# A change to a kernel

A Trainium2 kernel in raw Bass. Each change is traced through the code before it is run; then its result is given, and at the end why.

## The inputs

The reference program's inputs, by name, type and shape:

~~~text
x: float32 [8, 256, 256]
ctx_1024: float32 [8, 256, 256]
mask_BxSxS2_ik1: int32 [8, 256, 256]
L0_xattn_Wq: float32 [256, 256]
L0_xattn_bq: float32 [256]
L0_xattn_Wk: float32 [256, 256]
L0_xattn_bk: float32 [256]
L0_xattn_Wv: float32 [256, 256]
L0_xattn_bv: float32 [256]
L0_xattn_Wo: float32 [256, 256]
L0_xattn_bo: float32 [256]
L0_ffn_router_W: float32 [256, 8]
L0_ffn_router_b: float32 [8]
L0_ffn_W1: float32 [8, 256, 1024]
L0_ffn_b1: float32 [8, 1024]
L0_ffn_W2: float32 [8, 1024, 256]
L0_ffn_b2: float32 [8, 256]
L1_xattn_w_q: float32 [1024, 256]
L1_xattn_w_k: float32 [1024, 256]
L1_xattn_w_v: float32 [1024, 256]
L1_xattn_w_o: float32 [256, 1024]
L1_ffn_gate_w: float32 [8, 256]
L1_ffn_w1: float32 [8, 1024, 256]
L1_ffn_w2: float32 [8, 256, 1024]
L1_ffn_w3: float32 [8, 1024, 256]
L2_ffn_CB: float32 [256, 256]
L2_ffn_SCB: float32 [256]
L2_ffn_bias: float32 [256]
L3_xattn_Wq: float32 [256, 256]
L3_xattn_bq: float32 [256]
L3_xattn_Wk: float32 [256, 256]
L3_xattn_bk: float32 [256]
L3_xattn_Wv: float32 [256, 256]
L3_xattn_bv: float32 [256]
L3_ffn_w1: float32 [1024, 256]
L3_ffn_conv_w: float32 [1024, 1, 3]
L3_ffn_conv_b: float32 [1024]
L3_ffn_w2: float32 [256, 1024]
~~~

## The kernel

This version passes the check below. Parts that the changes do not touch are left out, as marked.

~~~python
from contextlib import ExitStack, contextmanager
import concourse.bass as bass
from concourse import mybir
F32 = mybir.dt.float32
F32R = mybir.dt.float32r
BF16 = mybir.dt.bfloat16
I32 = mybir.dt.int32
U32 = mybir.dt.uint32
ALU = mybir.AluOpType
ACT = mybir.ActivationFunctionType
AX = mybir.AxisListType
P = 128
B, S, D = 8, 256, 256
DK = D // P
TT = B * S // P
TB = S // P
# ... lines 17 to 140 left out
def attention0(nc, top, x, xt, io, consts):
# ... lines 142 to 147 left out
    with top.stage() as ctx:
# ... lines 149 to 169 left out
        (weights, ctx_in0, ctx_in1, mask_in, ones_set, q_proj, k_proj, v_proj, hi_done, rest_done, mid_done, lo_done,
         stacked, v_out, neg_ready, s_ready, max_done, mt_ready, mhi_done, mrest_done, mmid_done, mlo_done,
         mrow_landed, st_ready, exp_done, pv_done, o_out, l_ready, recip_done, norm_done, wo_ready, resid_done) = (
             top.semaphore("a0_" + n) for n in (
# ... lines 174 to 176 left out
                 "exp_done", "pv_done", "o_out", "l_ready", "recip_done", "norm_done", "wo_ready", "resid_done"))
# ... lines 178 to 186 left out
        def _(sp):
# ... lines 188 to 212 left out
            def feed(b, s, half, last):
                if not last:
# ... lines 215 to 232 left out
        def _(pe):
# ... lines 234 to 276 left out
            def weigh(b, s):
                pe.wait_ge(mrow_landed, (b + 1) * 48 + 16)
                pe.wait_ge(v_out, b + 1)
                for u in range(U + 1):
# ... lines 281 to 293 left out
                    if u > 0:
# ... lines 295 to 297 left out
                        if m == U // 2:
                            pe.wait_ge(resid_done, b + 1)
# ... lines 300 to 316 left out
            def batch(b, s, half, last):
                if not last:
                    project(b + 1, 1 - s, half + s, b * 2 + 1)
                weigh(b, s)
                if not last:
                    scores(b + 1, 1 - s, b)
                pe.wait_ge(v_out, b + 1 if last else b + 2)
                pe.wait_ge(lo_done, b * 2 + 2 if last else b * 2 + 4)
                spread_sums(b)
                if not last:
# ... lines 327 to 333 left out
        def _(act):
# ... lines 335 to 352 left out
            def batch(b, s, half, last):
                if not last:
# ... lines 355 to 361 left out
                if not last:
# ... lines 363 to 367 left out
        def _(dve):
            dve.sem_inc(neg_ready, 1)
            dve.sem_inc(norm_done, 1)
            dve.sem_inc(resid_done, 1)
# ... lines 372 to 410 left out
            def batch(b, s, half, last):
                if not last:
# ... lines 413 to 419 left out
                if not last:
# ... lines 421 to 430 left out
                if not last:
# ... lines 432 to 434 left out
                dve.tensor_tensor(xs, ps[:, 5, :].rearrange("p (t d) -> p t d", t=TB), xs, ALU.add
                                  ).then_inc(resid_done, 1)
# ... lines 437 to 440 left out
def attention1(nc, top, x, xt, io, consts):
# ... lines 442 to 446 left out
    with top.stage() as ctx:
# ... lines 448 to 467 left out
        (wq_in, wk_in, wv_in, wo_in, wq_high, wk_high, wv_high, wo_high, wq_split, wk_split, wv_split, wo_split,
         pads_set, ctx_in0, ctx_in1, src_high, src_split, q_proj, k_proj, v_proj, q_high, k_high, q_low, k_low,
         v_out, s_ready, max_done, bias_done, exp_done, recip_done, diag_done, t_ready, t_out0, t_out1, pv_done,
         o_high, o_low, wo_ready, resid_done) = (
             top.semaphore("a1_" + n) for n in (
# ... lines 473 to 476 left out
                 "pv_done", "o_high", "o_low", "wo_ready", "resid_done"))
# ... lines 478 to 489 left out
        def upto(pair, n, each=1, of=1):
            return pair * (2 * U // of * each) + (n + 1) * each
# ... lines 492 to 508 left out
        def _(pe):
# ... lines 510 to 528 left out
            def output(pair, m):
# ... lines 530 to 533 left out
                if m % U == 0:
                    pe.wait_ge(resid_done, 1 + upto(pair, m // U - 1, 1, U))
# ... lines 536 to 540 left out
            def turn(pair, u):
# ... lines 542 to 587 left out
            def step(pair, n):
                for behind, work in ((VALUE, values), (TURN, turn), (SCORE, scores), (OUT, output), (0, project)):
# ... lines 590 to 659 left out
        def _(dve):
            dve.sem_inc(resid_done, 1)
# ... lines 662 to 679 left out
            def residual(pair, u):
                dve.wait_ge(wo_ready, 12 + upto(pair, u))
                xs = x[:, bass.ds(pair * (2 * TB) + u // U * TB, TB), :]
                dve.tensor_tensor(xs, ps[:, OB, :].rearrange("p (t d) -> p t d", t=TB), xs, ALU.add
                                  ).then_inc(resid_done, 1)
# ... lines 685 to 722 left out
            def step(pair, n):
# ... lines 724 to 732 left out
                if is_unit(n - OUT) and (n - OUT) % U == U - 1:
                    residual(pair, n - OUT)
# ... lines 735 to 772 left out
def gates0(nc, top, logits, hot, weight, io):
    with top.stage() as ctx:
# ... lines 775 to 779 left out
        loaded, chain, shifted, exped = (top.semaphore("g0_" + n) for n in (
# ... lines 781 to 810 left out
def gates1(nc, top, logits, hot1, hot2, r1, r2, io):
    with top.stage() as ctx:
# ... lines 813 to 818 left out
        loaded, chain, shifted, exped = (top.semaphore("g1_" + n) for n in (
# ... lines 820 to 866 left out
def dispatch(nc, top, tag, xn, hots, dest, table, NT, xs, io, consts, ys=None):
    with top.stage() as ctx:
# ... lines 869 to 871 left out
        zeros, thr, index = sb("zeros", [P, D]), sb("thr", [P, TT]), sb("index", [P, NT])
# ... lines 873 to 882 left out
        loaded, chain, counted, zeroed, zero_set = (top.semaphore(tag + n) for n in (
# ... lines 884 to 887 left out
        def _(sp):
            sp.dma_start(thr[:, :], io["thr"]).then_inc(loaded, 16)
            sp.dma_start(index[:, :], io["index"][:, 0:NT]).then_inc(loaded, 16)
# ... lines 891 to 895 left out
        def _(dve):
# ... lines 897 to 935 left out
            step(dve.tensor_tensor(past[:, :, :], u[:, :].unsqueeze(1).to_broadcast([P, NT, E]),
                                   index[:, :].unsqueeze(2).to_broadcast([P, NT, E]), ALU.is_le))
# ... lines 938 to 956 left out
def expert_tiles(nc, top, tag, xs, ys, table, NT, io, consts, gated):
# ... lines 958 to 960 left out
    with top.stage() as ctx:
# ... lines 962 to 974 left out
        py = ctx.enter_context(nc.psum_tensor(tag + "py", [P, 2, 512], F32))
# ... lines 976 to 1010 left out
        def _(pe):
# ... lines 1012 to 1015 left out
            def turn(i, s, half):
# ... lines 1017 to 1021 left out
            def multiply(i, s, half, last=False):
# ... lines 1023 to 1034 left out
                if not last:
                    turn(i + 1, 1 - s, half + s)
# ... lines 1037 to 1046 left out
            turn(0, 0, 0)
# ... lines 1048 to 1052 left out
            multiply(NT - 1, (NT - 1) % 2, (NT - 1) // 2, last=True)
        @block.scalar
        def _(act):
# ... lines 1056 to 1063 left out
            def gate(i, s, half, last=False):
# ... lines 1065 to 1077 left out
                if not last:
# ... lines 1079 to 1090 left out
            gate(NT - 1, (NT - 1) % 2, (NT - 1) // 2, last=True)
# ... lines 1092 to 1145 left out
def linear_attention(nc, top, x, xt, io):
    with top.stage() as ctx:
# ... lines 1148 to 1152 left out
        loaded0, loaded1, copied, kv_ready, kv_out, o_ready, resid_done = (
            top.semaphore("a2_" + n) for n in (
                "loaded0", "loaded1", "copied", "kv_ready", "kv_out", "o_ready", "resid_done"))
# ... lines 1156 to 1170 left out
        def _(pe):
            pe.sem_inc(o_ready, 2)
            pe.sem_inc(kv_ready, 1)
            with pe.Fori(0, B // 2) as pair:
                for s, sem in enumerate((loaded0, loaded1)):
# ... lines 1176 to 1185 left out
                    pe.wait_ge(resid_done, b + 1)
# ... lines 1187 to 1201 left out
        def _(dve):
            dve.sem_inc(resid_done, 2)
            with dve.Fori(0, B // 2) as pair:
                for s in range(2):
# ... lines 1206 to 1208 left out
                    dve.tensor_tensor(xs, po[:, s, :, :], xs, ALU.add).then_inc(resid_done, 1)
def scaled_linear(nc, top, x, xt, io):
    with top.stage() as ctx:
# ... lines 1212 to 1217 left out
        loaded, scaled, copied, o_ready, o1_done, o2_done, resid_done = (
            top.semaphore("f2_" + n) for n in (
                "loaded", "scaled", "copied", "o_ready", "o1_done", "o2_done", "resid_done"))
# ... lines 1221 to 1247 left out
        def _(dve):
# ... lines 1249 to 1252 left out
            with dve.Fori(0, B // 2) as pair:
                for s in range(2):
# ... lines 1255 to 1260 left out
                    dve.wait_ge(resid_done, b)
# ... lines 1262 to 1265 left out
                    dve.tensor_tensor(xs, o2[:, s, :, :], xs, ALU.add).then_inc(resid_done, 1)
def attention3(nc, top, x, xt, io, consts):
    with top.stage() as ctx:
# ... lines 1269 to 1280 left out
        (weights, ctx_loaded, q_proj, k_proj, v_proj, q_out, k_out, v_out, s_ready, max_done, shift_done,
         exp_done, t_ready, t_out, l_done, o_ready, resid_done) = (
            top.semaphore("a3_" + n) for n in (
                "weights", "ctx_loaded", "q_proj", "k_proj", "v_proj", "q_out", "k_out", "v_out", "s_ready",
                "max_done", "shift_done", "exp_done", "t_ready", "t_out", "l_done", "o_ready", "resid_done"))
# ... lines 1286 to 1297 left out
        def _(pe):
            pe.wait_ge(weights, 16 * 6)
            with pe.Fori(0, B) as b:
# ... lines 1301 to 1337 left out
                pe.wait_ge(resid_done, 2 * b)
# ... lines 1339 to 1361 left out
        def _(dve):
            dve.wait_ge(weights, 16 * 6)
            with dve.Fori(0, B) as b:
# ... lines 1365 to 1373 left out
                dve.wait_ge(resid_done, 2 * b)
# ... lines 1375 to 1380 left out
                for q in range(TB):
                    xs = x[:, b * TB + q, :]
                    dve.scalar_tensor_tensor(out=xs, in0=po[:, q, :], scalar=rl[:, q:q + 1], in1=xs,
                                             op0=ALU.mult, op1=ALU.add).then_inc(resid_done, 1)
def bit_ffn(nc, top, x, ident, io, consts, out):
    BANKS = 3
    with top.stage() as ctx:
# ... lines 1388 to 1411 left out
        (w1_in, w2_in, conv_in, asum_done, sum_ready, wchain, w1_ready, w2_near, w2_ready, pads_set, magic_set,
         stats_done, comb, rooted, xn_done, prep, q1_done, q2_done, x_turned, x_high, x_low, h_ready, y0_done, y1_done,
         y2_done, silu_done, s_turned, red_done, s1_done, sq_done, q_turned, sqT_out, o_ready, resid_done, stored) = (
             top.semaphore("f3_" + n) for n in (
# ... lines 1416 to 1418 left out
                 "red_done", "s1_done", "sq_done", "q_turned", "sqT_out", "o_ready", "resid_done", "stored"))
# ... lines 1420 to 1430 left out
        def upto(pair, i, of=1):
            return pair * (2 * of) + (i + 1)
        @block.sync
        def _(sp):
# ... lines 1435 to 1440 left out
            with sp.Fori(0, B) as b:
                sp.wait_ge(resid_done, 2 * b + 2)
# ... lines 1443 to 1445 left out
        @block.vector
        def _(dve):
            dve.memset(magic[:, :], MAGIC).then_inc(magic_set, 1)
            for i, part in enumerate((xh, xl)):
                for end in (0, S + 1):
                    dve.tensor_scalar(part[:, :, :, end:end + 1],
                                      consts["ones"][:, 0:2 * DK].rearrange("p (s k) -> p s k", k=DK).unsqueeze(3),
                                      0.0, None, ALU.mult).then_inc(pads_set, 1)
            for t in range(TT):
                dve.bn_stats(stats[:, t, :], x[:, t, :]).then_inc(stats_done, 1)
            dve.wait_ge(stats_done, TT)
            step = chained(dve, comb)
            step(dve.tensor_tensor(total[:, :], stats[:, :, 1], stats[:, :, 4], ALU.add))
            step(dve.tensor_tensor(diff[:, :], stats[:, :, 1], stats[:, :, 4], ALU.subtract))
            step(dve.tensor_tensor(m2[:, :], stats[:, :, 2], stats[:, :, 5], ALU.add))
            step(dve.tensor_scalar(mean[:, :], total[:, :], 0.5, None, ALU.mult))
            step(dve.tensor_tensor(diff2[:, :], diff[:, :], diff[:, :], ALU.mult))
            step(dve.scalar_tensor_tensor(out=var[:, :], in0=diff2[:, :], scalar=D / 4.0, in1=m2[:, :],
                                          op0=ALU.mult, op1=ALU.add))
            step(dve.tensor_scalar(vareps[:, :], var[:, :], 1.0 / D, EPS, ALU.mult, ALU.add))
            for n, (w, w_in) in enumerate(((w1, w1_in), (w2, w2_in))):
                dve.wait_ge(w_in, 16)
                dve.tensor_reduce(asum[:, n:n + 1], w[:, :], AX.X, ALU.add, apply_absolute_value=True
                                  ).then_inc(asum_done, 1)
            dve.wait_ge(rooted, 1)
            step(dve.reciprocal(guess[:, :], root[:, :]))
            step(dve.tensor_tensor(total[:, :], guess[:, :], guess[:, :], ALU.mult))
            step(dve.tensor_tensor(diff[:, :], total[:, :], vareps[:, :], ALU.mult))
            step(dve.tensor_scalar(total[:, :], diff[:, :], -0.5, 1.5, ALU.mult, ALU.add))
            step(dve.tensor_tensor(rstd[:, :], guess[:, :], total[:, :], ALU.mult))
            dve.wait_ge(sum_ready, 1)
            step = chained(dve, wchain)
            step(dve.tensor_scalar(unit[:, :], po[:, 0:2], 1.0 / (D * F), 1e-5, ALU.mult, ALU.max))
            step(dve.reciprocal(scale[:, :], unit[:, :]))
            step(dve.tensor_scalar(wa[:, :], w1[:, :], scale[:, 0:1], -1.0, ALU.mult, ALU.max))
            step(dve.tensor_scalar(w1[:, :], wa[:, :], 1.0, MAGIC, ALU.min, ALU.add))
            dve.wait_ge(conv_in, 32)
            step(dve.tensor_scalar(cwu[:, :, :], cw[:, :, :], unit[:, 0:1], None, ALU.mult))
            def norm(pair, b, t):
                row = pair * (2 * TB) + (b * TB + t)
                if b >= 1:
                    dve.wait_ge(q1_done, upto(pair, 2 * b - 1, 2))
                dve.tensor_scalar(xn[:, t, :], x[:, row, :], mean[:, bass.ds(row, 1)], rstd[:, bass.ds(row, 1)],
                                  ALU.subtract, ALU.mult).then_inc(xn_done, 1)
            def token_scale(pair, b, k):
                if k == 0:
                    dve.wait_ge(xn_done, upto(pair, 2 * b + 1, 2))
                    ins = dve.tensor_reduce(amax[:, :], xn[:, :, :], AX.X, ALU.max, apply_absolute_value=True)
                else:
                    dve.wait_ge(prep, upto(pair, 5 * b + k - 1, 5))
                if k == 1:
                    ins = dve.tensor_scalar(amaxc[:, :], amax[:, :], 1e-5, None, ALU.max)
                if k == 2:
                    ins = dve.reciprocal(rec[:, :], amaxc[:, :])
                if k == 3:
                    ins = dve.tensor_scalar(qs[:, :], rec[:, :], 127.0, None, ALU.mult)
                if k == 4:
                    ins = dve.tensor_scalar(qr[:, :], amaxc[:, :], 1.0 / 127.0, None, ALU.mult)
                ins.then_inc(prep, 1)
            def unrounded(pair, b, t):
                dve.wait_ge(q1_done, upto(pair, 2 * b + t, 2))
                if b >= 1:
                    dve.wait_ge(x_turned, upto(pair, b - 1))
                dve.wait_ge(prep, upto(pair, 5 * b + 4, 5))
                dve.tensor_scalar(q2[:, t, :], q1[:, t, :], MAGIC, qr[:, t:t + 1], ALU.subtract, ALU.mult
                                  ).then_inc(q2_done, 1)
            def low_part(pair, b):
                dve.wait_ge(x_high, upto(pair, b))
                dve.tensor_tensor(xl[:, b % 2, :, 1:S + 1], px[:, :, :], xh[:, b % 2, :, 1:S + 1], ALU.subtract
                                  ).then_inc(x_low, 1)
            def first_tap(pair, b, f):
                dve.wait_ge(y0_done, upto(pair, FT * b + f, FT))
                dve.scalar_tensor_tensor(out=y[:, f, :], in0=ph[:, f % BANKS, 0:S], scalar=cwu[:, f, 0:1],
                                         in1=y[:, f, :], op0=ALU.mult, op1=ALU.add).then_inc(y1_done, 1)
            def last_tap(pair, b, f):
                dve.wait_ge(y1_done, upto(pair, FT * b + f, FT))
                dve.scalar_tensor_tensor(out=y[:, f, :], in0=ph[:, f % BANKS, 2:S + 2], scalar=cwu[:, f, 2:3],
                                         in1=y[:, f, :], op0=ALU.mult, op1=ALU.add).then_inc(y2_done, 1)
            def tile_scale(pair, b, t, k):
                i = TB * b + t
# ... lines 1526 to 1533 stand in the diff
                dve.wait_ge(red_done, upto(pair, 5 * i + k - 1, 5 * TB))
                if k == 1:
                    dve.tensor_scalar(saxc[:, c], sax[:, c], 1e-5, None, ALU.max).then_inc(red_done, 1)
                if k == 2:
                    dve.reciprocal(srec[:, c], saxc[:, c]).then_inc(red_done, 1)
# ... lines 1539 to 1544 stand in the diff
                    if i >= TB:
                        dve.wait_ge(sq_done, upto(pair, i - TB, TB))
                    dve.tensor_scalar(s1[:, t, :], pn[:, :], sqs[:, c], MAGIC, ALU.mult, ALU.add).then_inc(s1_done, 1)
            def residual(pair, b, t):
                xs = x[:, pair * (2 * TB) + (b * TB + t), :]
                dve.wait_ge(o_ready, upto(pair, TB * b + t, TB))
                if t == 0:
                    dve.wait_ge(red_done, upto(pair, 5 * (TB * b + 1) + 4, 5 * TB))
                dve.scalar_tensor_tensor(out=xs, in0=po[:, 0:D], scalar=sqr[:, t:t + 1], in1=xs,
                                         op0=ALU.mult, op1=ALU.add).then_inc(resid_done, 1)
            def step(pair, n):
                new, turn, hid, end, last = (is_batch(n - i) for i in range(5))
                for place in range(2 * FT + 2):
                    if turn and place < TB:
                        unrounded(pair, n - 1, place)
                    if end and 3 <= place < 9:
                        tile_scale(pair, n - 3, 0, place - 3)
                    if hid and place < 2 * FT:
# ... lines 1563 to 1573 stand in the diff
            every_step(dve, step)
        @block.scalar
        def _(act):
            act.wait_ge(comb, 7)
            act.activation(root[:, :], vareps[:, :], ACT.Sqrt).then_inc(rooted, 1)
            act.wait_ge(wchain, 4)
            act.activation(w1q[:, :, :].rearrange("p a b -> p (a b)"), w1[:, :], ACT.Copy, bias=-MAGIC
                           ).then_inc(w1_ready, 1)
            act.wait_ge(magic_set, 1)
            def rounded(pair, b):
                for t in range(TB):
                    act.wait_ge(prep, upto(pair, 5 * b + 3, 5))
                    if b >= 1:
                        act.wait_ge(q2_done, upto(pair, 2 * b - 1, 2))
                    act.activation(q1[:, t, :], xn[:, t, :], ACT.Identity, bias=magic[:, 0:1], scale=qs[:, t:t + 1]
                                   ).then_inc(q1_done, 1)
            def high_part(pair, b):
                act.wait_ge(x_turned, upto(pair, b))
                if b >= 2:
                    act.wait_ge(h_ready, upto(pair, FT * (b - 1) - 1, FT))
                act.activation(xh[:, b % 2, :, 1:S + 1], px[:, :, :], ACT.Copy).then_inc(x_high, 1)
            def middle_tap(pair, b, f):
                i = FT * b + f
                act.wait_ge(h_ready, upto(pair, i, FT))
                if i == 0:
                    act.wait_ge(wchain, 5)
                if b >= 1:
                    act.wait_ge(silu_done, upto(pair, 2 * (b - 1) + f // 4, 2))
                act.activation(y[:, f, :], ph[:, f % BANKS, 1:S + 1], ACT.Identity, bias=cb[:, f:f + 1],
                               scale=cwu[:, f, 1:2]).then_inc(y0_done, 1)
            def silu(pair, b, half):
                fs = slice(4 * half, 4 * half + 4)
                act.wait_ge(y2_done, upto(pair, FT * b + 4 * half + 3, FT))
                if b >= 2:
                    act.wait_ge(s_turned, upto(pair, TB * (b - 1) - 1, TB))
                act.activation(sT[:, b % 2, fs, :], y[:, fs, :], ACT.Silu).then_inc(silu_done, 1)
            def turned_back(pair, b, t):
                i = TB * b + t
                act.wait_ge(q_turned, upto(pair, i, TB))
                if i >= TB:
                    act.wait_ge(o_ready, upto(pair, i - TB, TB))
                act.activation(sqT[:, t, :, :], pb[:, :, :], ACT.Copy).then_inc(sqT_out, 1)
# ... lines 1616 to 1626 stand in the diff
                    if end and f == 7:
                        turned_back(pair, n - 3, 0)
                if new:
                    rounded(pair, n)
            every_step(act, step)
        @block.gpsimd
        def _(pool):
            pool.wait_ge(wchain, 2)
            pool.tensor_scalar(wb[:, :], w2[:, :], scale[:, 1:2], -1.0, ALU.mult, ALU.max).then_inc(w2_near, 1)
            pool.wait_ge(w2_near, 1)
            pool.tensor_scalar(w2[:, :], wb[:, :], 1.0, MAGIC, ALU.min, ALU.add).then_inc(w2_near, 1)
            pool.wait_ge(w2_near, 2)
            pool.tensor_scalar(w2q[:, :, :].rearrange("p a b -> p (a b)"), w2[:, :], MAGIC, None, ALU.subtract
                               ).then_inc(w2_ready, 1)
            pool.wait_ge(magic_set, 1)
            def whole(pair, b, t):
                i = TB * b + t
                pool.wait_ge(s1_done, upto(pair, i, TB))
                if i >= TB:
                    pool.wait_ge(q_turned, upto(pair, i - TB, TB))
                pool.tensor_tensor(sq[:, t, :], s1[:, t, :], magic[:, 0:1].to_broadcast([P, F]), ALU.subtract
                                   ).then_inc(sq_done, 1)
            def step(pair, n):
                for t in range(TB):
                    if is_batch(n - 3):
                        whole(pair, n - 3, t)
            every_step(pool, step)
        @block.tensor
        def _(pe):
            pe.wait_ge(asum_done, 2)
            pe.matmul(po[:, 0:2], consts["ones"][:, :], asum[:, :], start=True, stop=True).then_inc(sum_ready, 1)
            def turn_tokens(pair, b):
                pe.wait_ge(q2_done, upto(pair, 2 * b + 1, 2))
                if b >= 1:
                    pe.wait_ge(x_low, upto(pair, b - 1))
                for k in range(DK):
                    for t in range(TB):
                        mm = pe.transpose(px[:, k, t * P:(t + 1) * P], q2[:, t, k * P:(k + 1) * P], ident[:, :])
                mm.then_inc(x_turned, 1)
            def hidden(pair, b, f):
                if f == 0:
                    pe.wait_ge(x_low, upto(pair, b))
                    if b == 0:
                        pe.wait_ge(w1_ready, 1)
                        pe.wait_ge(pads_set, 4)
                before = f - BANKS if f >= BANKS else (6, 7, 5)[f] - FT
                if FT * b + before >= 0:
                    pe.wait_ge(y2_done, upto(pair, FT * b + before, FT))
                for i, (part, k) in enumerate((part, k) for part in (xh, xl) for k in range(DK)):
                    mm = pe.matmul(ph[:, f % BANKS, 0:S + 2], w1q[:, k, f * P:(f + 1) * P], part[:, b % 2, k, :],
                                   start=(i == 0), stop=(i == 2 * DK - 1))
                mm.then_inc(h_ready, 1)
            def turn_silu(pair, b, t):
                i = TB * b + t
                if t == 0:
                    pe.wait_ge(silu_done, upto(pair, 2 * b + 1, 2))
                if i >= 1:
                    pe.wait_ge(s1_done, upto(pair, i - 1, TB))
                for f in range(FT):
                    mm = pe.transpose(pn[:, f * P:(f + 1) * P], sT[:, b % 2, f, t * P:(t + 1) * P], ident[:, :])
                mm.then_inc(s_turned, 1)
            def turn_back(pair, b, t):
                i = TB * b + t
                pe.wait_ge(sq_done, upto(pair, i, TB))
                if i >= 1:
                    pe.wait_ge(sqT_out, upto(pair, i - 1, TB))
                for f in range(FT):
                    mm = pe.transpose(pb[:, f, :], sq[:, t, f * P:(f + 1) * P], consts["identb"][:, :])
                mm.then_inc(q_turned, 1)
            def product(pair, b, t):
                i = TB * b + t
                pe.wait_ge(sqT_out, upto(pair, i, TB))
                if i >= 1:
                    pe.wait_ge(resid_done, upto(pair, i - 1, TB))
                else:
                    pe.wait_ge(w2_ready, 1)
                for f in range(FT):
                    mm = pe.matmul(po[:, 0:D], sqT[:, t, f, :], w2q[:, f, :], start=(f == 0), stop=(f == FT - 1))
                mm.then_inc(o_ready, 1)
# ... lines 1706 to 1724 stand in the diff
        def sb(name, shape, dt=F32):
            return top.enter_context(nc.sbuf_tensor(name, shape, dt))
        x, xt = sb("x", [P, TT, D]), sb("xt", [P, DK, B * S])
        logits, hot1, hot2 = (sb(n, [P, TT, E]) for n in ("logits", "hot1", "hot2"))
        share1, share2 = sb("share1", [P, TT]), sb("share2", [P, TT])
        dest = sb("dest", [P, 2, TT], U32)
        NT0, NT1 = TT + E - 1, 2 * TT + E - 1
        table = sb("table", [1, NT1 + 2], I32)
        xs0, ys0 = (nc.dram_tensor(n, (NT0 * P, D), F32).ap() for n in ("sorted_x0", "sorted_y0"))
        xs1, ys1 = (nc.dram_tensor(n, (NT1 * P, D), F32).ap() for n in ("sorted_x1", "sorted_y1"))
        rw0, rw1 = sb("rw0", [P, DK, E]), sb("rw1", [P, DK, E])
        ident, identb = sb("ident", [P, P]), sb("identb", [P, P], BF16)
        ones = sb("ones", [P, P])
        trif, tri = sb("trif", [P, 2, P]), sb("tri", [P, 2, P], BF16)
        x_loaded, consts_loaded, consts_made = (top.enter_context(nc.semaphore(n)) for n in (
            "x_loaded", "consts_loaded", "consts_made"))
        stages = Stages(nc)
        consts = {"ident": ident, "identb": identb, "ones": ones, "tri": tri}
        with nc.Block() as block:
            @block.sync
            def _(sp):
                sp.dma_start(ident[:, :], io["ident"]).then_inc(consts_loaded, 16)
                sp.dma_start(trif[:, :, :], io["tri"].rearrange("t p n -> p t n")).then_inc(consts_loaded, 16)
                sp.dma_start(rw0[:, :, :], io["f0_rw"].rearrange("(k p) e -> p k e", p=P)).then_inc(consts_loaded, 16)
                sp.dma_start(rw1[:, :, :], io["f1_rw"].rearrange("(k p) e -> p k e", p=P)).then_inc(consts_loaded, 16)
                sp.dma_start(x[:, :, :], io["x"].rearrange("b (t p) d -> p (b t) d", p=P)).then_inc(x_loaded, 16)
                sp.wait_ge(consts_loaded, 64)
                sp.wait_ge(x_loaded, 16)
            @block.vector
            def _(dve):
                dve.memset(ones[:, :], 1.0).then_inc(consts_made, 1)
                dve.wait_ge(consts_loaded, 64)
                dve.tensor_copy(identb[:, :], ident[:, :]).then_inc(consts_made, 1)
                dve.tensor_scalar(tri[:, :, :], trif[:, :, :], NEG, None, ALU.mult).then_inc(consts_made, 1)
        if first <= 0 < sublayers:
            layer_norm(nc, stages, "n0_", x, xt, ident, first=x_loaded)
            attention0(nc, stages, x, xt, io, consts)
        if first <= 1 < sublayers:
            with nc.sbuf_tensor("xn0", [P, TT, D], F32) as xn:
                layer_norm(nc, stages, "n1_", x, xt, ident, router=(rw0, logits, xn))
                gates0(nc, stages, logits, hot1, share1, io)
                dispatch(nc, stages, "d0_", xn, [hot1], dest[:, 0:1, :], table[:, 0:NT0 + 2], NT0, xs0, io, consts)
            expert_tiles(nc, stages, "f0_", xs0, ys0, table, NT0, io, consts, gated=False)
            combine(nc, stages, "c0_", x, ys0, dest, [share1])
        if first <= 2 < sublayers:
            layer_norm(nc, stages, "n2_", x, xt, ident)
            attention1(nc, stages, x, xt, io, consts)
        if first <= 3 < sublayers:
            with nc.sbuf_tensor("xn1", [P, TT, D], F32) as xn:
                layer_norm(nc, stages, "n3_", x, xt, ident, router=(rw1, logits, xn))
                gates1(nc, stages, logits, hot1, hot2, share1, share2, io)
                dispatch(nc, stages, "d1_", xn, [hot1, hot2], dest, table, NT1, xs1, io, consts)
            expert_tiles(nc, stages, "f1_", xs1, ys1, table, NT1, io, consts, gated=True)
            combine(nc, stages, "c1_", x, ys1, dest, [share1, share2])
        if first <= 4 < sublayers:
            layer_norm(nc, stages, "n4_", x, xt, ident)
            linear_attention(nc, stages, x, xt, io)
        if first <= 5 < sublayers:
            layer_norm(nc, stages, "n5_", x, xt, ident)
            scaled_linear(nc, stages, x, xt, io)
        if first <= 6 < sublayers:
            layer_norm(nc, stages, "n6_", x, xt, ident)
            attention3(nc, stages, x, xt, io, consts)
        if sublayers > 7:
            bit_ffn(nc, stages, x, ident, io, consts, out)
        else:
            stored = top.enter_context(nc.semaphore("stored"))
            with nc.Block() as block:
                @block.sync
                def _(sp):
                    sp.dma_start(out.rearrange("b (t p) d -> p (b t) d", p=P), x[:, :, :]).then_inc(stored, 16)
                    sp.wait_ge(stored, 16)
def lay_out(i):
    import numpy as np
    def t(a):
        return np.ascontiguousarray(np.swapaxes(a, -1, -2))
    def rows(a):
        return np.ascontiguousarray(np.broadcast_to(a, (P, a.shape[0])))
    def padded(a):
        out = np.zeros(a.shape[:-1] + (H, 32), np.float32)
# ... lines 1805 to 1829 left out
    io["index"] = rows(np.arange(2 * TT + E, dtype=np.float32))
# ... lines 1831 to 1855 left out
~~~

## The check

Each version is built for the chip and then run in the instruction-level simulator with its race detector on. The run must end, and the outputs must be finite and agree with the reference within bounds. A version can fail by a data race, a semaphore race, a deadlock, NaN or inf, wrong values, a read of memory that it has not written, or a refusal by the build. The simulator fills memory that was never written with NaN and refuses most reads of bytes that still belong to an earlier tile. The race detector takes semaphore waits and drains, with what follows from them, as order. Queue order serves between TensorE's matmuls and transposes, except in the row-tile case below; on another engine it does not order a compute instruction's write after an earlier compute instruction's read, whatever the distance. It also counts as data races, when nothing orders them, two engines on one PSUM bank and 32-partition quadrant, reads included; two matmuls from different row tiles of one tiling mode into one bank and quadrant; and two Pool instructions in which different Q7 cores both read or both write the same 16 partitions, the cores being counted from each operand's start partition. A wait on an engine's compute instruction covers its earlier compute instructions. Most reads of SBUF or PSUM bytes last written under another tensor's name are refused, padding included.

## Change 1, to the kernel above

~~~diff
--- before.py
+++ after.py
@@ -1526,8 +1526,6 @@
                 c = slice(t, t + 1)
                 if k == 0:
                     dve.wait_ge(s_turned, upto(pair, i, TB))
-                    if i >= TB:
-                        dve.wait_ge(resid_done, upto(pair, i - TB, TB))
                     dve.tensor_reduce(sax[:, c], pn[:, :], AX.X, ALU.max, apply_absolute_value=True
                                       ).then_inc(red_done, 1)
                     return
@@ -1539,6 +1537,8 @@
                 if k == 3:
                     dve.tensor_scalar(sqs[:, c], srec[:, c], 127.0, None, ALU.mult).then_inc(red_done, 1)
                 if k == 4:
+                    if i >= TB:
+                        dve.wait_ge(resid_done, upto(pair, i - TB, TB))
                     dve.tensor_scalar(sqr[:, c], saxc[:, c], 1.0 / 127.0, unit[:, 1:2], ALU.mult, ALU.mult
                                       ).then_inc(red_done, 1)
                 if k == 5:
@@ -1563,11 +1563,11 @@
                         (first_tap, last_tap)[place % 2](pair, n - 2, place // 2)
                     if end and place >= 12:
                         tile_scale(pair, n - 3, 1, place - 12)
-                    if last and place in (2, 11):
-                        residual(pair, n - 4, (2, 11).index(place))
+                    if last and place in (4, 11):
+                        residual(pair, n - 4, (4, 11).index(place))
                     if new and place in (5, 6):
                         norm(pair, n, place - 5)
-                    if turn and place == 7:
+                    if turn and place == 9:
                         low_part(pair, n - 1)
                     if new and place in (9, 10, 12, 14, 16):
                         token_scale(pair, n, (9, 10, 12, 14, 16).index(place))
@@ -1616,11 +1616,11 @@
             def step(pair, n):
                 new, turn, hid, end, last = (is_batch(n - i) for i in range(5))
                 for f in range(FT):
-                    if last and f == 3:
+                    if last and f == 4:
                         turned_back(pair, n - 4, 1)
                     if hid:
                         middle_tap(pair, n - 2, f)
-                    if turn and f == 2:
+                    if turn and f == 3:
                         high_part(pair, n - 1)
                     if hid and f % 4 == 3:
                         silu(pair, n - 2, f // 4)
@@ -1706,19 +1706,20 @@
             def step(pair, n):
                 new, turn, hid, end, last = (is_batch(n - i) for i in range(5))
                 for f in range(FT):
-                    if turn and f == 1:
+                    if end and f in (2, 6):
+                        turn_silu(pair, n - 3, (2, 6).index(f))
+                    if last and f == 1:
+                        product(pair, n - 4, 0)
+                    if turn and f == 3:
                         turn_tokens(pair, n - 1)
-                    if last and f == 1:
+                    if last and f == 2:
                         turn_back(pair, n - 4, 1)
-                    if end and f in (2, 6):
-                        turn_silu(pair, n - 3, f // 4)
-                    if last and f == 4:
+                    if last and f == 5:
                         product(pair, n - 4, 1)
                     if hid:
                         hidden(pair, n - 2, f)
-                    if end and f == 7:
-                        turn_back(pair, n - 3, 0)
-                        product(pair, n - 3, 0)
+                if end:
+                    turn_back(pair, n - 3, 0)
             every_step(pe, step)
 def build(nc, io, out, sublayers=8, first=0):
     with ExitStack() as top:
~~~

### Trace

1. The hunks in order.
 - `tile_scale`: the `resid_done` wait moves from k == 0 (before the reduce into `sax`) to k == 4 (before the write of `sqr`).
 - DVE `step`: `residual(n-4, 0)` moves from place 2 to 4, and `low_part(n-1)` from place 7 to 9. Touched: `po`, `sqr`, `x`, `px`, `xh`, `xl`.
 - ACT `step`: `turned_back(n-4, 1)` moves from f 3 to 4, `high_part(n-1)` from f 2 to 3. Touched: `pb`, `sqT`, `px`, `xh`.
 - PE `step`: `turn_silu` goes first in f 2 and 6. `product(.,0)` moves from f 7 of step b+3 to f 1 of step b+4. `turn_tokens` moves from f 1 to 3, `turn_back(n-4, 1)` from f 1 to 2, `product(n-4, 1)` from f 4 to 5. `turn_back(n-3, 0)` now follows the f loop.

2. Sizes: `f // 4` and `4 * half + 3` with two halves give FT = 8, and TB = DK = 2. `every_step`, `is_batch` and the tensor declarations are left out. What follows numbers batches globally, as `upto` does.

3. Hunk 1: is `sqr` still protected? The reader is `residual(pair, b, t)`, scalar `sqr[:, t:t + 1]`. The next writer of that column is k == 4 for tile i = 2(b+1)+t, and it now waits `upto(pair, i - TB, TB)`, the increment of exactly that residual. For i = 2 the value is 1, residual of tile 0; for i = 3 it is 2; for i = 9 it is 8. The write after read is held.

4. What else did the removed wait cover? Queue order on DVE does not order a write after a read, so each scratch column needs a wait.
 - `sax`: written at k == 0 of tile i, last read at k == 1 of tile i-2. At k == 2 of tile i-2 DVE waits `red_done` `upto(pair, 5 * i + k - 1, ...)`, which is that k == 1 instruction. DVE has therefore waited for the reader before reaching the new reduce.
 - `saxc`: last read at k == 4 of tile i-2; k == 5 there waited for it.
 - `srec`: last read at k == 3, waited for at k == 4.
 - `sqs`: last read by k == 5 of tile i-2. The write at k == 3 of tile i waits for k == 2 of tile i, a later DVE instruction, and a wait covers earlier ones.
 - `s1` keeps its own `sq_done` wait.
 
 No scratch column relied on the removed position.

5. `red_done` counting: five increments per tile, k = 0 to 4, all by DVE. Tile 0 runs at places 3 to 8 and tile 1 at 12 to 17, so increments keep tile order. `residual` with t == 0 waits `5 * (TB * b + 1) + 4`, completed a step earlier. At place 4 the count is already higher, and a greater-or-equal wait admits that. Reading `sqr` at place 4 precedes the k == 4 rewrite at place 7; residual 1 at place 11 precedes place 16. The moved wait is therefore on an instruction already issued.

6. New PE order in step n: hidden 0; product(n-4,0), hidden 1; turn_silu(n-3,0), turn_back(n-4,1), hidden 2; turn_tokens(n-1), hidden 3; hidden 4; product(n-4,1), hidden 5; turn_silu(n-3,1), hidden 6; hidden 7; turn_back(n-3,0).
 Can `product(n-4, 0)` hang at f 1? It needs `sqT_out` of tile 2b, ACT's f 7 in the previous step, which follows `turn_back(b, 0)` at PE's end of that step. Except in the `w2_ready` branch, it also needs `resid_done` of tile 2b-1, place 11 of the previous step. Both are earlier.

7. DVE place 3 waits `s_turned` for turn_silu(n-3,0) at PE f 2. That needs `silu_done` and `s1_done` of tile 2b-1, from the previous step. Hidden 0 and 1 wait for `y2_done` of f 6 and 7 of the previous batch and for `x_low` of the previous step. No current DVE place beyond 3 is needed.
 Place 4: first_tap 2 needs hidden 2, behind `turn_back(n-4, 1)`. That waits `sq_done` (s1 at place 17 of the previous step) and `sqT_out` of tile 2b (previous step's ACT f 7). The residual at place 4 then needs product(n-4,0), PE f 1. This closes.

8. The middle of the step. turn_tokens at f 3 needs `q2_done`, places 0 and 1, and the previous `x_low`. ACT f 3: middle tap 3, then high_part on `x_turned`, then silu half 0 on `y2_done` of f 3, DVE place 7. ACT f 4: turned_back(n-4,1) on PE f 2, and, where its traced i >= TB, `o_ready` of product(n-5,1), the previous step. Then middle tap 4.
 DVE places 8 and 9 need middle tap 4; `low_part` at place 9 then finds `x_high` raised at ACT f 3. Had low_part stayed ahead of place 7, silu would not stand before high_part anyway, so no loop exists there.
 product(n-4,1) at PE f 5 needs ACT f 4 and `resid_done` of residual 0 at place 4. Hidden 5 follows and feeds places 10 and 11, where residual 1 waits for that product. No cycle.

9. The end. turn_silu(n-3,1) needs `s1_done` of tile 2b, place 8. Place 12 then reduces. turn_back(n-3,0) needs Pool's `whole(.,0)`, released by place 8 and by the earlier `q_turned`, and `sqT_out` of tile 2b-1, ACT f 4. ACT f 7 waits for that transpose and for `o_ready` of product(n-4,0), PE f 1, then runs `rounded`. Pool's `whole(.,1)` needs place 17 and PE f 2. All are reachable. At n = 4 `product(., 0)` takes the `w2_ready` branch, for batch 0 and, in the loop's second trip, for batch 2; at the last step both products lie under `last`, beside the code that already ran there.

10. Memory under the new order.
 - `po`: each product waits for the previous tile's residual, except in the `w2_ready` branch, where for batch 2 hidden 0's earlier `y2_done` wait on a later DVE instruction covers that residual; each residual waits for its own product.
 - `pb`: each turn_back waits for the previous tile's `sqT_out`. Tile order 2b-1 (f 2) then 2b (end) is kept.
 - `pn`: turn_silu waits for the previous `s1_done`, so both DVE reads are over.
 - `sqT`: turned_back waits for the product two tiles back where its traced i >= TB; for tile 5, traced with i = 1, its `q_turned` wait, on a later PE instruction, covers that product.
 - `px`: ACT reads, then DVE through `x_high`, and the next turn_tokens waits `x_low`; the two readers stay ordered, as the Trainium skill's PSUM page demands of ScalarE with VectorE in one bank and quadrant.
 - `xl`: low_part(b) follows high_part(b), which waited for hidden(b-2, 7).
 
 Bank addresses themselves stand in omitted lines, and the diff alters none.

11. Values: `(2, 6).index(f)` equals the old `f // 4`. Per-semaphore increment order for `q_turned`, `o_ready`, `sqT_out` and `resid_done` stays tile by tile. Shapes and operands are unchanged.

12. Forecast: no fault is met. The riskiest new access is the reduce into `sax` without the residual wait; `dve.wait_ge(red_done, upto(pair, 5 * i + k - 1, 5 * TB))` at k == 2 of the tile two before closes it. A pass is expected.

Verdict before the run: it passes the check (chance of passing: 91 in 100).

### Result

The version passed the check.

## Why change 1 passed

A near version deadlocked:

~~~text
DeadlockException: Deadlock detected!
simulate(): machine quiescent with 15 timeline(s) still parked — deadlock:
  Core 0: DVE waits for an instruction of its own.
  The program has branches, so an instruction said to be still to come may never run.
  Core 0: DVE is stuck at I-10063 (TensorReduce, kernel.py:1531): f3_resid_done (Sem225) is 0 and must be >= 1. DVE I-10086 (TensorScalarPtr, kernel.py:1553) would add 1, but comes 8 instructions after this wait, on the same engine; 11 more instructions would add to it.
[cut]
~~~

From that version to this one:

~~~diff
--- before.py
+++ after.py
@@ -1527,6 +1527,4 @@
                 if k == 0:
                     dve.wait_ge(s_turned, upto(pair, i, TB))
-                    if i >= TB:
-                        dve.wait_ge(resid_done, upto(pair, i - TB, TB))
                     dve.tensor_reduce(sax[:, c], pn[:, :], AX.X, ALU.max, apply_absolute_value=True
                                       ).then_inc(red_done, 1)
@@ -1540,4 +1538,6 @@
                     dve.tensor_scalar(sqs[:, c], srec[:, c], 127.0, None, ALU.mult).then_inc(red_done, 1)
                 if k == 4:
+                    if i >= TB:
+                        dve.wait_ge(resid_done, upto(pair, i - TB, TB))
                     dve.tensor_scalar(sqr[:, c], saxc[:, c], 1.0 / 127.0, unit[:, 1:2], ALU.mult, ALU.mult
                                       ).then_inc(red_done, 1)
~~~

The easiest place to break was the `resid_done` wait of `tile_scale`, because this change moves `residual(n-4, 0)` from place 2 to place 4. The code decides: DVE runs its own queue in order, so a wait for an increment of DVE must stand behind the instruction that makes it.

`tile_scale(pair, n - 3, 0, place - 3)` runs k == 0 at place 3 and k == 4 at place 7. The wait `upto(pair, i - TB, TB)` asks for the residual two tiles back, now at place 4. With the wait in k == 4, place 7 follows place 4. For the other tile, k == 4 is place 16 and its residual place 11.

The near version keeps the wait in k == 0. Its message shows DVE stuck at a TensorReduce, `f3_resid_done` 0 where 1 is needed, and the adding TensorScalarPtr 8 instructions later on the same engine. That fits tile 2, batch 1, n = 4: `upto` gives 0 + 1. In the kernel before the change the residual at place 2 preceded the reduce at place 3.

The wait still guards what it must, since `sqr` is written only in k == 4. The reduce writes `sax`, whose earlier reader is awaited through `red_done`.

On a chip. No chip run of this version is shown, and a pass in the simulator leaves that open.

The trace in hindsight. The forecast was right. Step 5 decided it: place 4 before place 7 and place 11 before place 16, so the wait is "on an instruction already issued". Steps 3 and 4 showed that `sqr` is still guarded and that no scratch column needed the old position; the near run shows why it had to move.

Step 8 is false in "Had low_part stayed ahead of place 7": it stood in place 7 itself, after `last_tap` of f 3; nothing rested on it.

Step 12 named the `sax` reduce as riskiest; the near run shows the order of wait and residual was the sharper risk.

Steps 2 and 10 rest on left-out lines, `every_step`, `is_batch` and the bank addresses; the pass settles these for the simulator only.

To carry over. When a software-pipelined schedule moves an instruction later on an engine, check every wait on that same engine for its increment: each must still come after it in queue order, and if the wait is moved too, it must still precede the write it guards.
